# A change to a kernel

A Trainium2 kernel in raw Bass. Each change is traced through the code before it is run; then its result is given, and at the end why.

## The inputs

The reference program's inputs, by name, type and shape:

~~~text
x: float32 [6250, 256]
src: int32 [100000]
dst: int32 [100000]
edge_attr_16: float32 [100000, 16]
edge_attr_4: float32 [100000, 4]
L0_gnn_W_n: float32 [256, 256]
L0_gnn_attn_l: float32 [8, 32, 4]
L0_gnn_attn_r: float32 [8, 32, 4]
L0_gnn_attn_m: float32 [8, 16, 4]
L1_gnn_pW0: float32 [256, 256]
L1_gnn_pb0: float32 [256]
L1_gnn_lW0: float32 [256, 256]
L1_gnn_lb0: float32 [256]
L1_gnn_rW0: float32 [256, 256]
L1_gnn_pW1: float32 [256, 256]
L1_gnn_pb1: float32 [256]
L1_gnn_lW1: float32 [256, 256]
L1_gnn_lb1: float32 [256]
L1_gnn_rW1: float32 [256, 256]
L1_gnn_pW2: float32 [256, 256]
L1_gnn_pb2: float32 [256]
L1_gnn_lW2: float32 [256, 256]
L1_gnn_lb2: float32 [256]
L1_gnn_rW2: float32 [256, 256]
L1_gnn_ln_w: float32 [256]
L1_gnn_ln_b: float32 [256]
~~~

## The kernel

This version passes the check below. Parts that the changes do not touch are left out, as marked.

~~~python
import numpy as np
import concourse.bass as bass
from concourse import mybir
from contextlib import ExitStack
from itertools import count
fp32 = mybir.dt.float32
fp32r = mybir.dt.float32r
fp16 = mybir.dt.float16
int32 = mybir.dt.int32
uint8 = mybir.dt.uint8
ALU = mybir.AluOpType
ACT = mybir.ActivationFunctionType
# ... lines 13 to 15 left out
HEADS, HD, KINDS, FEATS = 8, 32, 4, 16
LAYERS = 3
BLOCKS = -(-N // P)
TILES = 7
# ... lines 20 to 22 left out
RING = 7
# ... lines 24 to 36 left out
HW = HD + 1
WIDE = HEADS * HW
# ... lines 39 to 109 left out
        self.sem, self.buffers = sem, buffers
    def done(self, n):
        return self.buffers + n + 1
# ... lines 113 to 117 left out
        sem = nc.alloc_semaphore(f"{name}_{key}")
# ... lines 119 to 132 left out
        sem = nc.alloc_semaphore(f"{name}_{key}")
# ... lines 134 to 148 left out
PREPARED = dict(
    zeroed=0, iota=0, dv=0, weights=None, left_in=None, right_in=None, edge_weights=None, indices=None, others=None,
# ... lines 151 to 153 left out
def prepare(nc, m, a, s, later):
# ... lines 155 to 164 left out
    with nc.Block(no_gpsimd_drain=True) as block:
        @block.gpsimd
        def _(pool):
# ... lines 168 to 172 left out
            for h in range(HEADS):
                pool.dma_start(m.attn_diag[h % 4 * HD:(h % 4 + 1) * HD, h // 4, HEADS * KINDS + h * KINDS:HEADS * KINDS + (h + 1) * KINDS],
                               a["L0_gnn_attn_r"][h]).then_inc(s["right_in"], 16)
            blanks = m.node_rows.rearrange("p k j c -> p (k j) c")[:, :, 0:WIDE].rearrange("p r (h c) -> p r h c", c=HW)
            nc.gpsimd.memset(blanks[:, :, :, HD], 0.0).then_inc(s["blank"].sem, 1)
# ... lines 178 to 231 left out
        def _(sp):
# ... lines 233 to 251 left out
            sp.dma_start(m.w_node[:, :, 0:D], a["L0_gnn_W_n"].rearrange("(k p) n -> p k n", p=P)).then_inc(s["weights"], 16)
# ... lines 253 to 266 left out
        def _(act):
            act.wait_ge(s["zeroed"].sem, 1)
            for h in range(HEADS):
                act.dma_start(m.attn_diag[h % 4 * HD:(h % 4 + 1) * HD, h // 4, h * KINDS:(h + 1) * KINDS],
# ... lines 271 to 276 left out
            def normed(n):
# ... lines 278 to 280 left out
                nc.scalar.activation(m.root[:, n, :], m.root[:, n, :], ACT.Relu,
                                     bias=m.shift[:, g, j:j + 1], scale=m.rstd[:, g, j:j + 1]).then_inc(s["h"].sem, 1)
# ... lines 283 to 307 left out
        def _(dve):
# ... lines 309 to 323 left out
            def evacuate(n):
# ... lines 325 to 328 left out
                nc.vector.tensor_copy(m.node_rows[:, n // GROUP % 2, n % GROUP, 0:WIDE].rearrange("p (h c) -> p h c", c=HW)[:, :, 0:HD],
                                      product(n)[:, 0:D].rearrange("p (h c) -> p h c", c=HD)).then_inc(s["evac"].sem, 1)
# ... lines 331 to 448 left out
        def _(pe):
# ... lines 450 to 470 left out
            pe.wait_ge(s["weights"], 16)
# ... lines 472 to 581 left out
def norm_apply(nc, act, m, s, rows, func, n):
    act.wait_ge(s["shift"].sem, s["shift"].done(n))
    act.wait_ge(s["h_free"].sem, s["h_free"].free(n))
    nc.scalar.activation(m.b_h[:], rows, func, bias=m.b_shift[:, 0:1], scale=m.b_rstd[:, 0:1]).then_inc(s["h"].sem, 1)
# ... lines 586 to 601 left out
class AttentionNodes:
# ... lines 603 to 633 left out
    def vector(nc, dve, m, s):
# ... lines 635 to 637 left out
        def second(n):
# ... lines 639 to 645 left out
            nc.vector.tensor_scalar(m.b_weight[:], heads[:, :, HD], 1.0e-30, None, ALU.max).then_inc(s["floors"].sem, 1)
# ... lines 647 to 652 left out
            nc.vector.tensor_tensor(m.b_o[:].rearrange("p (h c) -> p h c", c=HD), heads[:, :, 0:HD],
                                    m.b_weight[:, :, None].to_broadcast([P, HEADS, HD]), ALU.mult).then_inc(s["norm"].sem, 1)
# ... lines 655 to 672 left out
class LayerNodes:
# ... lines 674 to 746 left out
    def scalar(self, nc, act, m, s):
# ... lines 748 to 756 left out
        def second(n):
            if there(n):
                act.wait_ge(s["o"].sem, s["o"].done(n))
                nc.scalar.activation(m.b_ey[:], m.b_o[:], ACT.Square, accum_out=m.b_norm2[:, 0:1]).then_inc(s["norm2"].sem, 1)
                if not self.final:
                    act.wait_ge(s["inv_norm"].sem, s["inv_norm"].done(n))
                    act.wait_ge(s["htrans"].sem, s["htrans"].free(n))
                    nc.scalar.activation(m.b_h[:], m.b_o[:], ACT.Silu, scale=m.b_inv_norm[:, 0:1]).then_inc(s["h"].sem, 1)
# ... lines 765 to 822 left out
    before, slots = steps_done(q - 1) if q else DENSE_EARLY, len(TAKEN[q])
# ... lines 824 to 876 left out
LAYERED = dict(
    rows0=None, rows1=None, rows2=None, rows3=None, rows4=None, rows5=None, rows6=None, rows7=None, rows8=None, rows9=None,
    placed=0, places=None, onehot=0, summed=2, kept=2, flipped=2, merged=1, small0=None, small1=None, pair0=None,
# ... lines 880 to 882 left out
def layers(nc, m, a, block, s, stored):
# ... lines 884 to 893 left out
    def _(pool):
        for w in sweeps:
# ... lines 896 to 898 left out
            for v in range(w.chunk0 * DEPTH, (w.chunk0 + WORK) * DEPTH):
                k = v % QUADS
                if v >= QUADS:
                    pool.wait_ge(s["summed"].sem, s["summed"].done((v - QUADS) // DEPTH))
# ... lines 903 to 942 left out
    def _(pe):
# ... lines 944 to 955 left out
        def flip(w, q):
            u, rows = w.chunk0 + q, lanes_of(q) * LANE
            pe.wait_ge(s["kept"].sem, s["kept"].done(u))
# ... lines 959 to 1004 left out
        for w in sweeps:
# ... lines 1006 to 1009 left out
            def chunk(q):
                u = w.chunk0 + q
                def sums(r):
# ... lines 1013 to 1018 left out
                    if r == DEPTH - 1:
                        last.then_inc(s["summed"].sem, 1)
# ... lines 1021 to 1039 left out
                pe.wait_ge(s["onehot"].sem, s["onehot"].done(u))
                pe.wait_ge(s["kept"].sem, s["kept"].free(u))
# ... lines 1042 to 1053 left out
    def _(dve):
        def compare(w, q):
            u, tiles = w.chunk0 + q, chunk_tiles(q)
            dve.wait_ge(s["summed"].sem, s["summed"].free(u))
            at = tiles[0] - FIRST_TILE
            nc.vector.tensor_tensor(m.lane_hot[:, u % 2, 0:len(tiles), :], m.iota_row[:, None, 0:LANE].to_broadcast([P, len(tiles), LANE]),
                                    m.dst_at[:, at:at + len(tiles)][:, :, None].to_broadcast([P, len(tiles), LANE]),
                                    ALU.is_equal).then_inc(s["onehot"].sem, 1)
# ... lines 1062 to 1114 left out
        def finish(w, i):
# ... lines 1116 to 1129 left out
            dve.wait_ge(s[f"kept{i % 2}"], 16 * (i // 2 + 1))
# ... lines 1131 to 1173 left out
    def _(act):
        def keep(w, q):
            u = w.chunk0 + q
            act.wait_ge(s["summed"].sem, s["summed"].done(u))
            act.wait_ge(s["flipped"].sem, s["flipped"].free(u))
            rows = lanes_of(q) * LANE
            nc.scalar.activation(m.kept_sums[0:rows, u % 2, :], m.ps[0:rows, 6 + u % 2, 0:D], ACT.Copy).then_inc(s["kept"].sem, 1)
# ... lines 1181 to 1197 left out
        def x1_in(w, i):
# ... lines 1199 to 1204 left out
            act.dma_start(final_x[i % 2], block_rows(m.x1, w.block(i))).then_inc(s[f"kept{i % 2}"], 16)
# ... lines 1206 to 1209 left out
        def second(w, i):
            rows_out(w, i)
            x1_in(w, i + 1)
            message_out(w, i)
            if not w.there(i):
                return
            u = w.slot0 + i
            if not w.final:
                act.wait_ge(s["o"].sem, s["o"].done(u))
                nc.scalar.activation(m.b_ey[:], m.b_o[:], ACT.Square, accum_out=m.b_norm2[:, 0:1]).then_inc(s["norm2"].sem, 1)
                act.wait_ge(s["inv_norm"].sem, s["inv_norm"].done(u))
                act.wait_ge(s["htrans"].sem, s["htrans"].free(u))
                nc.scalar.activation(m.b_h[:], m.b_o[:], ACT.Silu, scale=m.b_inv_norm[:, 0:1]).then_inc(s["h"].sem, 1)
                return
            act.wait_ge(s["shift"].sem, s["shift"].done(i))
            if i >= 2:
                act.wait_ge(s[f"saved{i % 2}"], 16 * (i // 2))
            else:
                for parity in range(2):
                    act.wait_ge(s[f"put{parity}"], 16 * ((w.slot0 + 1 - parity) // 2))
            nc.scalar.activation(m.l_msg[:, i % 2, :], m.b_o[:], ACT.Identity, bias=m.b_shift[:, 0:1],
                                 scale=m.b_inv_norm[:, 0:1]).then_inc(s["h"].sem, 1)
        def turn(w, part):
            act.wait_ge(s["streamed"].sem, s["streamed"].done(w.step0 + (part + 1) * BLOCKS - 1))
            used = w.slot0 + (ORDER.index(PASS_AT[part] // P - 1) if part else ORDER.index(DENSE_BLOCKS - 1) - BLOCKS)
            if used >= 0:
                act.wait_ge(s["lmm"].sem, s["lmm"].done(used))
            cols = PASS_COLS[part]
            for k in range(2):
                last = nc.scalar.activation(m.agg_t[:, k, 0:cols], m.ps[:, 2 + k, 0:cols], ACT.Copy)
            last.then_inc(s["turned"].sem, 1)
        def cast(u):
            g, j = divmod(u, BUNCH)
            act.wait_ge(s[f"small{g % BUNCHES}"], 16 * (g // BUNCHES + 1))
            if u >= STREAM:
                act.wait_ge(s["streamed"].sem, s["streamed"].done(u - STREAM))
            cols = PASS_COLS[u % STEPS // BLOCKS]
            nc.scalar.activation(m.a_rows[:, u % STREAM, 0:cols].rearrange("p (k n) -> p k n", n=STRIPE),
                                 m.a_small[:, g % BUNCHES, 0:cols // STRIPE, j * STRIPE:(j + 1) * STRIPE], ACT.Copy).then_inc(s["cast"].sem, 1)
        ready = 0
        for w in sweeps:
            turns = 0
            x1_in(w, 0)
            def chunk(q):
                nonlocal turns, ready
                while ready < min(w.step0 + (steps_done(q - 1) if q else 0) + STREAM, LAYERS * STEPS):
                    cast(ready)
                    ready += 1
                if q < WORK - 1:
                    keep(w, q)
                for k, i in enumerate(w.slots_at(q)):
                    first(w, i)
                    while ready < min(w.step0 + combine_after(q, k) + STREAM, LAYERS * STEPS):
                        cast(ready)
                        ready += 1
                    second(w, i)
                if q == WORK - 1:
                    keep(w, q)
                if turns < PASSES and steps_done(q) >= (turns + 1) * BLOCKS:
                    turn(w, turns)
                    turns += 1
            w.walk(chunk, lambda i: first(w, i), lambda i: second(w, i))
        for parity in range(2):
            act.wait_ge(s[f"saved{parity}"], 16 * ((BLOCKS + 1 - parity) // 2))
SORTED = 8
STRIPE_AT = BLOCKS * D - 2 * BLOCKS * STRIPE // 4
STRIPE_BLOCKS = [STRIPE_AT // D, (STRIPE_AT + BLOCKS * STRIPE // 4) // D]
ATTENDED = dict(
    rows0=None, rows1=None, rows2=None, rows3=None, rows4=None, rows5=None, rows6=None, ends0=None, ends1=None, edges0=None,
    edges1=None, edges2=None, edges3=None, edges4=None, edges5=None, distance=0, oht=0, right=1, kinds=1, masked=0,
    scored=0, leaky=0, xt=1, bwd=0, mt=1, diff=1, expd=2, denoms=0, weighed=0, apart=0, onehot=0, shifted=0, summed=2, kept=2,
    store0=None, store1=None, sums=None, recips=0, norm=0, x1=0, stats=0, mv=0, newton=0, inv_norm=0, shift=0,
    h=0, x1_put=None, htrans=0, ht=0, proj=0, evac=0, relu=0, put=None, runs=None, sorting=0, picked=0, taken=0, marked=0, crossed=0, packed=0, built0=None, built1=None)
def attention(nc, m, a, block, s):
    featT = a["edge_attr_16"]
    mask = a["edge_attr_4"]
    ring_heads = [m.ring[:, k, :, 0:WIDE].rearrange("p t (h c) -> p t h c", c=HW) for k in range(RING)]
    loads = 4
    slot_at = {}
    for n in range(BLOCKS - 2):
        g, q = divmod(n + 2, GROUP)
        slot_at[SUPER * g + STARTS[q] + 3] = n
    slot_at[CHUNKS + 1], slot_at[CHUNKS + 2] = BLOCKS - 2, BLOCKS - 1
    assert len(slot_at) == BLOCKS and max(slot_at) == CHUNKS + 2
    steps = CHUNKS + 7
    def at_step(c, later):
        n = slot_at.get(c - later)
        return [] if n is None else [n]
    def stored(eng, chunks):
        for parity in range(2):
            eng.wait_ge(s[f"store{parity}"], 16 * ((chunks + 1 - parity) // 2))
    def edges_in(eng, c):
        eng.wait_ge(s[f"edges{c % EDGES}"], 16 * loads * (c // EDGES + 1))
    def rows_in(eng, c):
        eng.wait_ge(s[f"rows{c % RING}"], 16 * TILES * (c // RING + 1))
    def score_at(c):
        return HEADS + c % SLOTS * TILES * HEADS
    @block.gpsimd
    def _(pool):
        nc.gpsimd.iota(m.run_row, [[1, RUN_ROW]], base=0, channel_multiplier=0,
                       allow_small_or_imprecise_dtypes=True).then_inc(s["runs"], 1)
        for c in range(CHUNKS):
            if c >= RING:
                pool.wait_ge(s["summed"].sem, s["summed"].done(c - RING))
            gather_chunk(pool, m, s, c, c % RING, ROW, m.table0)
    @block.sync
    def _(sp):
        def load(c):
            k = c % EDGES
            if c >= EDGES:
                sp.wait_ge(s["right"].sem, s["right"].done(c - EDGES))
                sp.wait_ge(s["masked"].sem, s["masked"].done(c - EDGES))
                sp.wait_ge(s["bwd"].sem, s["bwd"].done(c - EDGES))
            first = window(sp, m, c)
            sem = s[f"edges{k}"]
            sp.dma_start(m.right[:, k, :], m.right_dram[bass.ds(first, P)]).then_inc(sem, 16)
            sp.dma_start(m.e_featT[:, k, :], featT[c:c + 1].rearrange("o f e -> (o f) e")).then_inc(sem, 16)
            sp.dma_start(m.e_mask[:, k, :], mask[c:c + 1].rearrange("o p n -> (o p) n")).then_inc(sem, 16)
            sp.dma_start(m.flags[:, k, :], bass.AP(tensor=m.flag_dram.tensor, offset=m.flag_dram.offset + c * CHUNK,
                                                   ap=[[P, TILES], [0, HEADS], [1, REACH + 1]])).then_inc(sem, 16)
        def load_ends(c):
            k = c % ENDS
            if c >= ENDS:
                sp.wait_ge(s["oht"].sem, s["oht"].done(c - ENDS))
            sp.dma_start(m.dst_bc[:, k, :], a["dst_edges"][c:c + 1].to_broadcast([P, CHUNK])).then_inc(s[f"ends{k}"], 16)
        def window_out(c):
            at = window(sp, m, c)
            if c:
                stored(sp, c)
            sp.wait_ge(s["kept"].sem, s["kept"].done(c))
            sp.dma_start(m.sums[bass.ds(at, P)], m.sums_out[:, c % 2, :]).then_inc(s[f"store{c % 2}"], 16)
        def sums_in(n):
            stored(sp, load_after(n) + 1)
            if n:
                sp.wait_ge(s["x1"].sem, s["x1"].done(n - 1))
            sp.dma_start(m.b_sums[:], block_rows(m.sums, n)).then_inc(s["sums"], 16)
            sp.dma_start(m.b_x[:], block_rows(a["x"], n)).then_inc(s["sums"], 16)
        def x1_out(n):
# ... lines 1348 to 1385 left out
    def _(pe):
# ... lines 1387 to 1406 left out
        def to_heads(c):
            if c + 1 < CHUNKS:
                pe.wait_ge(s["leaky"].sem, s["leaky"].done(c + 1))
            if c:
                pe.wait_ge(s["bwd"].sem, s["bwd"].done(c - 1))
# ... lines 1412 to 1415 left out
            last.then_inc(s["xt"].sem, 1)
        def to_edges(c):
            cols = TILES * HEADS
            pe.wait_ge(s["bwd"].sem, s["bwd"].done(c))
            nc.tensor.transpose(m.ps[:, 1, 512 - cols:512], m.seg_max, m.ident[0:cols, 0:cols]).then_inc(s["mt"].sem, 1)
        def sum_tiles(c, tiles):
# ... lines 1422 to 1424 left out
            if tiles[0] == 0:
                pe.wait_ge(s["denoms"].sem, s["denoms"].done(c))
                pe.wait_ge(s["weighed"].sem, s["weighed"].done(c))
                pe.wait_ge(s["onehot"].sem, s["onehot"].done(c))
                pe.wait_ge(s["kept"].sem, s["kept"].free(c))
# ... lines 1430 to 1434 left out
            if c:
                pe.wait_ge(s["kept"].sem, s["kept"].done(c - 1))
                pe.wait_ge(s["shifted"].sem, s["shifted"].done(c - 1))
                last = nc.tensor.matmul(m.ps[:, 6 + parity, 0:SUMC], m.shift_mat[:, parity, :], m.sums_out[:, 1 - parity, :],
                                        start=False, stop=True)
            last.then_inc(s["summed"].sem, 1)
# ... lines 1441 to 1482 left out
                kinds_of(c + 3)
            kind_tiles(c + 3, range(0, TILES))
            if 0 <= c + 1 < CHUNKS:
                to_heads(c + 1)
            if 0 <= c < CHUNKS:
                to_edges(c)
            if 0 <= c + 3 < CHUNKS:
                left_of(c + 3)
            for q in first_duo(c):
                cross(q)
            sum_tiles(c - 1, range(0, HELD))
            for q in later_duos(c):
                cross(q)
            sum_tiles(c - 1, range(HELD, TILES))
            if SORT_FROM < c <= SORT_FROM + 4:
                pick(c - SORT_FROM - 1)
            for n in at_step(c, 3):
                project(n)
            for n in at_step(c, 2):
                turn(n)
    @block.vector
    def _(dve):
        def score_of(c):
            k = c % EDGES
            at, cols = score_at(c), TILES * HEADS
            kinds4 = m.ps[:, 0, 0:TILES * 32].rearrange("p (t h n) -> p t h n", t=TILES, n=KINDS)
            prod4 = m.kinds.rearrange("p (t h n) -> p t h n", t=TILES, n=KINDS)
            mask4 = m.e_mask[:, k, :].rearrange("p (t n) -> p t n", n=KINDS)[:, :, None, :].to_broadcast([P, TILES, HEADS, KINDS])
            edges_in(dve, c)
            dve.wait_ge(s["kinds"].sem, s["kinds"].done(c))
            nc.vector.tensor_tensor(prod4, kinds4, mask4, ALU.mult).then_inc(s["masked"].sem, 1)
            dve.wait_ge(s["masked"].sem, s["masked"].done(c))
            nc.vector.tensor_reduce(m.score0, m.kinds.rearrange("p (f n) -> p f n", n=KINDS), AX.X, ALU.add).then_inc(s["scored"].sem, 1)
            dve.wait_ge(s["scored"].sem, c + max(0, c - 2) + 1)
            last = nc.vector.scalar_tensor_tensor(m.score[:, at:at + cols], m.score0, SLOPE, m.score0, ALU.mult, ALU.max)
            if c % SLOTS == 0:
                tile = m.score0[:, 0:HEADS]
                last = nc.vector.scalar_tensor_tensor(m.score[:, HEADS + SLOTS * cols:], tile, SLOPE, tile, ALU.mult, ALU.max)
            if c % SLOTS == SLOTS - 1:
                tile = m.score0[:, cols - HEADS:]
                last = nc.vector.scalar_tensor_tensor(m.score[:, 0:HEADS], tile, SLOPE, tile, ALU.mult, ALU.max)
            last.then_inc(s["leaky"].sem, 1)
            nc.vector.memset(m.ring[:, c % RING, :, WIDE:SUMC], 1.0)
        def run_maxima(c):
            k, cols = c % EDGES, TILES * HEADS
            edges_in(dve, c)
            dve.wait_ge(s["xt"].sem, s["xt"].done(c))
            forward = m.b_ey[0:cols, 0:REACH]
            nc.vector.tensor_tensor_scan(forward, m.flags[:, k, 0:REACH], m.ps[0:cols, 1, P - RUN:2 * P + RUN],
                                         -FAR, ALU.add, ALU.max).then_inc(s["scored"].sem, 1)
            dve.wait_ge(s["scored"].sem, min(c + 3, CHUNKS) + c + 1)
            nc.vector.tensor_tensor_scan(m.run_max[:, RUN:][:, ::-1], m.flags[:, k, RUN + 1:REACH + 1][:, ::-1],
                                         forward[:, RUN:][:, ::-1], -FAR, ALU.add, ALU.max).then_inc(s["bwd"].sem, 1)
        def below_max(c):
            at, cols = score_at(c), TILES * HEADS
            dve.wait_ge(s["mt"].sem, s["mt"].done(c))
            if c:
                dve.wait_ge(s["denoms"].sem, s["denoms"].done(c - 1))
            nc.vector.tensor_tensor(m.diff, m.score[:, at:at + cols], m.ps[:, 1, 512 - cols:512],
                                    ALU.subtract).then_inc(s["diff"].sem, 1)
        def shifting(c):
            if c >= 2:
                dve.wait_ge(s["summed"].sem, s["summed"].done(c - 2))
            nc.vector.tensor_scalar(m.shift_mat[:, c % 2, :], m.step[:], m.shift_by[:, c:c + 1], None,
                                    ALU.is_equal).then_inc(s["shifted"].sem, 1)
        def weigh(c):
            k = c % RING
            dve.wait_ge(s["expd"].sem, s["expd"].done(c))
            weights = m.weights[:, c % 2].rearrange("p (t h) -> p t h", h=HEADS)
            nc.vector.tensor_tensor(ring_heads[k][:, :, :, 0:HD], ring_heads[k][:, :, :, 0:HD],
                                    weights[:, :, :, None].to_broadcast([P, TILES, HEADS, HD]),
                                    ALU.mult).then_inc(s["weighed"].sem, 1)
        def sort_piece(piece):
            sorting = s["sorting"].sem
            if piece == 0:
                dve.wait_ge(s["runs"], 65)
                for rows, some in ((slice(0, P), slice(0, FULL)), (slice(0, LAST), slice(FULL, SORTS))):
                    last = nc.vector.tensor_copy(m.run_dst[rows, some, :], m.run_dst_i[rows, some, :])
                last.then_inc(sorting, 1)
                nc.vector.tensor_copy(m.cell_row, m.run_row[:, 0:CROSS])
                return
            if piece == 1:
                dve.wait_ge(sorting, 2)
                for rows, some in ((slice(0, P), slice(0, FULL)), (slice(0, LAST), slice(FULL, SORTS))):
                    nc.vector.tensor_scalar(m.run_low[rows, some], m.run_dst[rows, some, 0], 1.0 / WIN, None, ALU.mult)
                    last = nc.vector.tensor_scalar(m.run_high[rows, some], m.run_dst[rows, some, RUN_EDGES], 1.0 / WIN, None, ALU.mult)
                last.then_inc(sorting, 1)
                dve.wait_ge(sorting, 3)
                nc.vector.memset(m.run_low[0:1, 0:1], -1.0).then_inc(sorting, 1)
                dve.wait_ge(sorting, 4)
            halves = ((0, SORTS // 2), (SORTS // 2, SORTS))[piece - 1]
            for j in range(*halves):
                rows = slice(0, P if j < FULL else LAST)
                last = nc.vector.tensor_scalar(m.run_pick[rows, j, :], m.run_row[rows, 0:WINS], m.run_low[rows, j:j + 1], None, ALU.is_gt)
            last.then_inc(sorting, 1)
            dve.wait_ge(sorting, 3 + 2 * piece)
            for j in range(*halves):
                rows = slice(0, P if j < FULL else LAST)
                last = nc.vector.scalar_tensor_tensor(m.run_pick[rows, j, :], m.run_row[rows, 0:WINS], m.run_high[rows, j:j + 1],
                                                      m.run_pick[rows, j, :], ALU.is_le, ALU.mult)
            last.then_inc(sorting, 1)
        def take(part):
            kind, r = divmod(part, 2)
            found, sorting = m.ps[:, 3 + r, 0:WINS], s["sorting"].sem
            at = SORTED + 4 * part
            dve.wait_ge(s["picked"].sem, s["picked"].done(part))
            if kind == 0:
                nc.vector.scalar_tensor_tensor(m.run_some, m.run_row[:, 0:WINS], -float(WIN), found, ALU.mult, ALU.add).then_inc(sorting, 1)
                dve.wait_ge(sorting, at + 1)
                nc.vector.tensor_scalar(m.run_out, m.run_some, 0.0, SPARE, ALU.is_lt, ALU.mult).then_inc(sorting, 1)
                dve.wait_ge(sorting, at + 2)
                nc.vector.scalar_tensor_tensor(m.run_out, m.run_some, WIN - 0.5, m.run_out, ALU.is_gt, ALU.max).then_inc(sorting, 1)
                dve.wait_ge(sorting, at + 3)
                nc.vector.scalar_tensor_tensor(m.cell_at[:, r, :], m.run_out, SPARE, m.run_some, ALU.mult, ALU.add).then_inc(sorting, 1)
                dve.wait_ge(sorting, at + 4)
            else:
                nc.vector.tensor_copy(m.run_block_i, found).then_inc(sorting, 1)
                dve.wait_ge(sorting, at + 1)
                nc.vector.tensor_scalar(m.run_block_i, m.run_block_i, 7, None, ALU.logical_shift_right).then_inc(sorting, 1)
                dve.wait_ge(sorting, at + 2)
                nc.vector.tensor_copy(m.run_some, m.run_block_i).then_inc(sorting, 1)
                dve.wait_ge(sorting, at + 3)
                nc.vector.scalar_tensor_tensor(m.lane_of[:, r, :], m.run_some, -float(P), found, ALU.mult, ALU.add)
                nc.vector.scalar_tensor_tensor(m.cell_at[:, r, :], m.run_some, float(WIN), m.cell_at[:, r, :], ALU.mult, ALU.add).then_inc(sorting, 1)
                dve.wait_ge(sorting, at + 4)
            nc.vector.memset(m.run_mark, 0.0).then_inc(s["taken"].sem, 1)
        def mark(q):
            if q >= MARKS:
                dve.wait_ge(s["crossed"].sem, s["crossed"].done(q - MARKS))
            for i in range(2):
                for r in range(2):
                    w = 2 * q + i
                    nc.vector.tensor_scalar(m.cell_marks[:, q % MARKS, 2 * i + r, :], m.cell_row, m.cell_at[:, r, w:w + 1], None, ALU.is_equal)
                    last = nc.vector.tensor_scalar(m.lane_marks[:, q % MARKS, 2 * i + r, :], m.cell_row[:, 0:P], m.lane_of[:, r, w:w + 1],
                                                   None, ALU.is_equal)
            last.then_inc(s["marked"].sem, 1)
        def node(n):
            dve.wait_ge(s["sums"], 32 * n + 32)
            heads = m.b_sums[:, 0:WIDE].rearrange("p (h c) -> p h c", c=HW)
            nc.vector.tensor_scalar(m.b_degree[:], m.b_sums[:, WIDE:SUMC], 1.0, None, ALU.max)
            nc.vector.tensor_scalar(m.b_weight[:], heads[:, :, HD], 1.0e-30, None, ALU.max).then_inc(s["recips"].sem, 1)
            dve.wait_ge(s["recips"].sem, second_of(n) - 1)
            nc.vector.reciprocal(m.inv_deg[:, n:n + 1], m.b_degree[:])
            nc.vector.reciprocal(m.b_weight[:], m.b_weight[:]).then_inc(s["recips"].sem, 1)
            dve.wait_ge(s["recips"].sem, second_of(n))
            if n:
                dve.wait_ge(s["x1_put"], 16 * n)
                dve.wait_ge(s["h"].sem, s["h"].done(n - 1))
            nc.vector.tensor_tensor(m.b_o[:].rearrange("p (h c) -> p h c", c=HD), heads[:, :, 0:HD],
                                    m.b_weight[:, :, None].to_broadcast([P, HEADS, HD]), ALU.mult).then_inc(s["norm"].sem, 1)
            dve.wait_ge(s["norm"].sem, second_of(n) - 1)
            nc.vector.tensor_tensor(m.b_o[:], m.b_o[:], m.b_x[:], ALU.add).then_inc(s["x1"].sem, 1)
        def node_norm(n):
            dve.wait_ge(s["x1"].sem, s["x1"].done(n))
            norm_statistics(nc, dve, m, s, m.b_o[:], n)
            dve.wait_ge(s["mv"].sem, s["mv"].done(n))
            nc.vector.tensor_scalar(m.b_norm2[:], m.b_mv[:, 1:2], LN_EPS, None, ALU.add).then_inc(s["norm"].sem, 1)
            dve.wait_ge(s["norm"].sem, second_of(n))
            inverse_sqrt(nc, dve, m, s, n)
            dve.wait_ge(s["inv_norm"].sem, s["inv_norm"].done(n))
            nc.vector.scalar_tensor_tensor(m.b_shift[:], m.b_mv[:, 0:1], -1.0, m.b_inv_norm[:],
                                           ALU.mult, ALU.mult).then_inc(s["shift"].sem, 1)
        def biased(n):
            dve.wait_ge(s["proj"].sem, s["proj"].done(n))
            if n:
                dve.wait_ge(s["put"], 16 * n)
            nc.vector.tensor_tensor(m.b_msg[:], m.ps[:, 5, 0:D], m.bias[:, 0, 0:D], ALU.add)
            nc.vector.tensor_tensor(m.root[:, n, :], m.ps[:, 5, D:2 * D], m.bias[:, 0, D:2 * D], ALU.add).then_inc(s["evac"].sem, 1)
        nc.vector.memset(m.score, 0.0).then_inc(s["sorting"].sem, 1)
        dve.wait_ge(s["sorting"].sem, 1)
        for c in range(-4, steps):
            if 0 <= c - 1 < CHUNKS:
                below_max(c - 1)
            if 0 <= c + 2 < CHUNKS:
                score_of(c + 2)
            if 0 <= c < CHUNKS:
                run_maxima(c)
            if 0 <= c - 1 < CHUNKS:
                weigh(c - 1)
            if SORT_FROM - 2 <= c <= SORT_FROM:
                sort_piece(c - SORT_FROM + 2)
            if SORT_FROM + 1 < c <= SORT_FROM + 5:
                take(c - SORT_FROM - 2)
            for q in duos_at(c):
                mark(q)
            for n in at_step(c, 4):
                for buffer, block in enumerate(STRIPE_BLOCKS):
                    if n == block:
                        dve.wait_ge(s[f"built{buffer}"], 16 * stores_before(STRIPES, buffer))
                biased(n)
            for n in at_step(c, 1):
                node_norm(n)
            for n in at_step(c, 0):
                node(n)
            if 0 < c < CHUNKS:
                shifting(c)
    @block.scalar
    def _(act):
        def soften(c):
            act.wait_ge(s["diff"].sem, s["diff"].done(c))
            if c >= 2:
                act.wait_ge(s["weighed"].sem, s["weighed"].done(c - 2))
            nc.scalar.activation(m.weights[:, c % 2], m.diff, ACT.Exp, scale=1.0 / 3.0).then_inc(s["expd"].sem, 1)
            nc.scalar.activation(ring_heads[c % RING][:, :, :, HD], m.diff.rearrange("p (t h) -> p t h", h=HEADS), ACT.Exp,
                                 scale=1.0 / 3.0).then_inc(s["denoms"].sem, 1)
        def other_side(c):
            act.wait_ge(s[f"ends{c % ENDS}"], 16 * (c // ENDS + 1))
            if c:
                act.wait_ge(s["right"].sem, s["right"].done(c - 1))
            nc.scalar.activation(m.one_hotT, m.dst_bc[:, c % ENDS, :], ACT.Abs, bias=m.window_p[:, c:c + 1],
                                 scale=-1.0).then_inc(s["distance"].sem, 1)
            act.wait_ge(s["distance"].sem, s["distance"].done(c))
            nc.scalar.activation(m.one_hotT, m.one_hotT, ACT.Relu, bias=1.0, scale=-1.0).then_inc(s["oht"].sem, 1)
        def own_side(c):
            if c >= 2:
                act.wait_ge(s["summed"].sem, s["summed"].done(c - 2))
            for t in range(TILES):
                at = c * TILES + t
                last = nc.scalar.activation(m.one_hot[:, c % 2, t, :], m.iota_row[:, 0:P], ACT.Abs,
                                            bias=m.dst_rel[:, at:at + 1], scale=-1.0)
            last.then_inc(s["apart"].sem, 1)
            act.wait_ge(s["apart"].sem, s["apart"].done(c))
            nc.scalar.activation(m.one_hot[:, c % 2], m.one_hot[:, c % 2], ACT.Relu, bias=1.0, scale=-1.0).then_inc(s["onehot"].sem, 1)
        def keep(c):
            act.wait_ge(s["summed"].sem, s["summed"].done(c))
            if c >= 2:
                act.wait_ge(s[f"store{c % 2}"], 16 * (c // 2))
            nc.scalar.activation(m.sums_out[:, c % 2, :], m.ps[:, 6 + c % 2, 0:SUMC], ACT.Copy).then_inc(s["kept"].sem, 1)
        def normed(n):
            act.wait_ge(s["shift"].sem, s["shift"].done(n))
            if n:
                act.wait_ge(s["htrans"].sem, s["htrans"].done(n - 1))
            nc.scalar.activation(m.b_h[:], m.b_o[:], ACT.Relu, bias=m.b_shift[:, 0:1],
                                 scale=m.b_inv_norm[:, 0:1]).then_inc(s["h"].sem, 1)
        def turned(n):
            act.wait_ge(s["htrans"].sem, s["htrans"].done(n))
            if n:
                act.wait_ge(s["proj"].sem, s["proj"].done(n - 1))
            nc.scalar.activation(m.b_hT[:], m.turned_h, ACT.Copy).then_inc(s["ht"].sem, 1)
        def pack(q):
            stripe, place = divmod(q, STRIPE_DUOS)
            buffer = buffer_of(stripe)
            act.wait_ge(s["crossed"].sem, s["crossed"].done(q))
            if place == 0 and stores_before(stripe, buffer):
                act.wait_ge(s[f"built{buffer}"], 16 * stores_before(stripe, buffer))
            out = m.stripes[:, buffer, :].rearrange("p (b n) -> p b n", n=STRIPE)[:, :, 2 * WIN * place:2 * WIN * (place + 1)]
            nc.scalar.activation(out.rearrange("p b (i n) -> p i b n", i=2), m.ps[:, 3:5, 0:CROSS].rearrange("p i (b n) -> p i b n", n=WIN),
                                 ACT.Copy).then_inc(s["packed"].sem, 1)
            if place == STRIPE_DUOS - 1:
                act.wait_ge(s["packed"].sem, s["packed"].done(q))
                act.dma_start(m.adj[stripe], m.stripes[:, buffer, :]).then_inc(s[f"built{buffer}"], 16)
        def positive(n):
            act.wait_ge(s["evac"].sem, s["evac"].done(n))
            nc.scalar.activation(m.b_msg[:], m.b_msg[:], ACT.Relu).then_inc(s["relu"].sem, 1)
        for c in range(-4, steps):
            if 0 <= c - 1 < CHUNKS:
                soften(c - 1)
            for q in first_duo(c - 1):
                pack(q)
            if 0 <= c < CHUNKS:
                own_side(c)
            for q in later_duos(c - 1):
                pack(q)
            if 0 <= c - 2 < CHUNKS:
                keep(c - 2)
            for n in at_step(c, 3):
                turned(n)
            if 0 <= c + 4 < CHUNKS:
                other_side(c + 4)
            for n in at_step(c, 1):
# ... lines 1753 to 1755 left out
def any_tile(nc, m, a, name, cols, table, into, attend):
    stack, block, s = phase(nc, name, edges=None, edges_free=1, index=0, got=None, scores=0, sT=0, sTc=0, rowmax=0,
                            same=0, first=0, uniq=0, work=0, ready=0, put=None, summed=0, merged=0, expd=0)
    weigh = attend == "sum"
    tiles = CHUNKS * TILES
    with stack:
# ... lines 1762 to 1789 left out
        def _(pe):
            with pe.Fori(0, tiles) as t:
# ... lines 1792 to 1803 left out
                else:
                    pe.wait_ge(s["ready"].sem, s["ready"].done(t))
                    width = SUMC if weigh else D
                    nc.tensor.matmul(m.ps[:, 0, 0:width], m.g_same, m.g_rows[:, 0:width],
                                     start=True, stop=True).then_inc(s["summed"].sem, 1)
        @block.vector
        def _(dve):
            with dve.Fori(0, tiles) as t:
# ... lines 1812 to 1849 left out
                else:
                    if weigh:
# ... lines 1852 to 1856 left out
                        dve.wait_ge(s["expd"].sem, s["expd"].done(t))
                        heads = m.g_rows[:, 0:WIDE].rearrange("p (h c) -> p h c", c=HW)
                        link(nc.vector.tensor_tensor(heads[:, :, 0:HD], heads[:, :, 0:HD],
                                                     heads[:, :, HD:HW].to_broadcast([P, HEADS, HD]), ALU.mult))
                    nc.vector.memset(m.g_kinds, 0.0).then_inc(s["ready"].sem, 1)
                    dve.wait_ge(s["summed"].sem, s["summed"].done(t))
# ... lines 1863 to 1865 left out
        if weigh:
            @block.scalar
            def _(act):
                with act.Fori(0, tiles) as t:
                    act.wait_ge(s["first"].sem, s["first"].done(t))
                    nc.scalar.activation(m.g_rows[:, 0:WIDE].rearrange("p (h c) -> p h c", c=HW)[:, :, HD],
                                         m.g_score, ACT.Exp, scale=1.0 / 3.0).then_inc(s["expd"].sem, 1)
# ... lines 1873 to 1891 left out
def build(nc, a):
# ... lines 1893 to 1908 left out
    with ExitStack() as ctx:
# ... lines 1910 to 2015 left out
        m.odd_low = part(ring, CHUNKS * TILES)
        m.base_all = part(ring, PLACE_GROUPS * DEPTH)
        m.pair_first = part(ring, PAIRS, int32)
        m.pair = part(ring, PAIRED)
        m.place = m.base_all[:, PLACE_OFF:PLACE_OFF + PLACES]
        m.node_hT = part(ring, 6 * D).rearrange("p (j n) -> p j n", j=3)
        assert at[0] <= ring_cols
        attend_cols = CHUNK + ENDS * CHUNK + EDGES * P + REACH + EDGES * (REACH + 1 + TILES * KINDS + HEADS * KINDS) \
            + TILES * 32 + 2 * TILES * HEADS + SLOTS * TILES * HEADS + 2 * HEADS
        layer_cols = HELD_ROWS * D + 2 * HALF + 2 * WIDTH * LANE + 2 * VIEW + 2 * TURNED + 2 * D + PAIRED
        work = sb("attention_work", [P, max(attend_cols, layer_cols)])
        at[0] = 0
        m.one_hotT = part(work, CHUNK)
        m.dst_bc = part(work, ENDS * CHUNK, int32).rearrange("p (k e) -> p k e", k=ENDS)
        m.e_featT = part(work, EDGES * P)[0:TILES * FEATS].rearrange("p (k e) -> p k e", k=EDGES)
        m.run_max = part(work, REACH)[0:TILES * HEADS]
        m.seg_max = m.run_max[:, RUN:RUN + P]
        m.flags = part(work, EDGES * (REACH + 1))[0:TILES * HEADS].rearrange("p (k e) -> p k e", k=EDGES)
        m.e_mask = part(work, EDGES * TILES * KINDS).rearrange("p (k e) -> p k e", k=EDGES)
        m.right = part(work, EDGES * HEADS * KINDS).rearrange("p (k e) -> p k e", k=EDGES)
        m.kinds = part(work, TILES * 32)
        m.score0 = part(work, TILES * HEADS)
        m.score = part(work, SLOTS * TILES * HEADS + 2 * HEADS)
        m.diff = part(work, TILES * HEADS)
        at[0] = 0
        m.node_rows = part(work, 2 * GROUP * (ROW + 32)).rearrange("p (k j c) -> p k j c", k=2, c=ROW + 32)
        m.node_bn = part(work, BLOCKS * 6).rearrange("p (g j c) -> p g j c", g=GROUPS, c=6)
        assert at[0] <= max(attend_cols, layer_cols)
        at[0] = 0
        m.m_rows = part(work, HELD_ROWS * D).rearrange("p (k e) -> p k e", k=HELD_ROWS)
        m.agg_t = part(work, 2 * HALF).rearrange("p (k e) -> p k e", k=2)
        m.lane_hot = part(work, 2 * WIDTH * LANE).rearrange("p (k t n) -> p k t n", k=2, t=WIDTH)
        m.lane_put = part(work, 2 * VIEW).rearrange("p (k n) -> p k n", k=2)
        m.turned_sums = part(work, 2 * TURNED).rearrange("p (k n) -> p k n", k=2)
        m.l_msg = part(work, 2 * D).rearrange("p (k n) -> p k n", k=2)
        m.dst_at = part(work, PAIRED)
        assert at[0] == layer_cols
        at[0] = 0
        m.quad_ring = part(ring, QUADS * LANES * D).rearrange("p (k t c) -> p k t c", k=QUADS, t=LANES)
        m.kept_sums = part(ring, 2 * D).rearrange("p (k n) -> p k n", k=2)
        m.a_rows = nc.alloc_sbuf_tensor_at("count_rows", [P, STREAM, HALF], fp32r, offset=ring_at + 4 * at[0])
        at[0] += STREAM * HALF
        assert at[0] <= ring_cols
        high_at = -(-nc.sbuf_base // 32) * 32
        m.high = sb("high_rows", [P, SPLITS, D], fp32r)
        m.low = sb("low_rows", [P, SPLITS, D], fp32r)
        marks = 2 * MARKS * 4 * (P + CROSS)
        if marks > 2 * 4 * SPLITS * D:
            sb("marks_end", [P, (marks - 2 * 4 * SPLITS * D) // 4])
        assert marks <= nc.sbuf_base - high_at
        m.lane_marks = nc.alloc_sbuf_tensor_at("lane_marks", [P, MARKS, 4, P], fp16, offset=high_at)
        m.cell_marks = nc.alloc_sbuf_tensor_at("cell_marks", [P, MARKS, 4, CROSS], fp16, offset=high_at + 2 * MARKS * 4 * P)
        m.cell_row = sb("cell_row", [P, CROSS], fp16)[:]
        at[0] = 0
        m.g_scores = root[:, 0:CHUNKS * TILES * HEADS].rearrange("p (t h) -> p t h", h=HEADS)
        m.g_rows, m.g_old = part(work, ROW), part(work, SUMC)
        m.g_same, m.g_masked = part(work, P), part(work, P)
        m.g_dst_bc = part(work, P, int32)
        m.g_featT = part(work, P)[0:FEATS]
        m.g_scoreT = part(work, P)[0:HEADS]
        m.g_wide = part(work, HEADS * P).rearrange("p (h e) -> p h e", h=HEADS)
        m.g_mask, m.g_right, m.g_kinds = part(work, KINDS), part(work, 32), part(work, 32)
        m.g_score0, m.g_score, m.g_max = part(work, HEADS), part(work, HEADS), part(work, HEADS)
        m.g_src, m.g_dst, m.g_once = part(work, 1, int32), part(work, 1, int32), part(work, 1, int32)
# ... lines 2080 to 2086 stand in the diff
        prepare(nc, m, a, prepared, (attended, layered))
        nc.clear_and_free_semaphores(handles_of(prepared))
        irregular = nc.values_load(m.irregular[0:1, 0:1], min_val=0, max_val=3 * CHUNKS * CHUNK + P * 4 * CHUNKS)
        with nc.If(irregular < 1):
            with nc.Block(no_gpsimd_drain=True) as block:
                attention(nc, m, a, block, attended)
                layers(nc, m, a, block, layered, attended)
        with nc.Else():
            load_destinations(nc, m, a)
            any_start(nc, m, a, m.max_dram, HEADS, -FAR)
            any_tile(nc, m, a, "anymax", ROW, m.table0, m.max_dram, "max")
            any_start(nc, m, a, m.sums, SUMC, 0.0)
            any_tile(nc, m, a, "anysum", ROW, m.table0, m.sums, "sum")
            nodes_alone(nc, m, a, "attnodes", AttentionNodes)
            for l in range(LAYERS):
                any_start(nc, m, a, m.agg_dram, D, 0.0)
                load_destinations(nc, m, a)
                any_tile(nc, m, a, f"any{l}", D, m.tables[l], m.agg_dram, None)
                nodes_alone(nc, m, a, f"nodes{l}", LayerNodes(l))
        nc.clear_and_free_semaphores(handles_of(attended) + handles_of(layered))
        nc.all_engine_barrier()
def kernel(**inputs):
    import concourse.bacc as _bacc
    from concourse import mybir as _mybir
    from concourse.bass_utils import run_bass_kernel_spmd as _run
    rows = CHUNKS * CHUNK
    def padded(x, n, fill):
        x = np.asarray(x)
        out = np.full((n,) + x.shape[1:], fill, x.dtype)
        out[:x.shape[0]] = x
        return out
    floor = np.zeros((1, CHUNKS + 1), np.int32)
    for g in range(SUPERS):
        for q, start in enumerate(STARTS):
            floor[0, g * SUPER + start + 2] = (g * GROUP + q - DELAY + 2) * P
    arrays = {"chunk_floor": floor[:, 0:CHUNKS]}
    for name, value in inputs.items():
        value = np.asarray(value)
        if name == "x":
            arrays[name] = padded(value, BLOCKS * P, 0)
        elif name == "src":
            arrays[name] = padded(value, rows, 0).reshape(-1, P).T
        elif name == "dst":
            line = padded(value, rows, BLOCKS * P - 1)
            before = np.concatenate([np.full(1, -1, line.dtype), line[:-1]])
            arrays["dst_line"] = line.reshape(P, -1)
            arrays["dst_line_before"] = before.reshape(P, -1)
            arrays["dst_edges"] = line.reshape(CHUNKS, CHUNK)
            arrays["chunk_first"] = line[0::CHUNK].reshape(1, CHUNKS)
            arrays["chunk_last"] = line[CHUNK - 1::CHUNK].reshape(1, CHUNKS)
            arrays["dst"] = line.reshape(-1, P).T
        elif name == "edge_attr_16":
            arrays[name] = padded(value, rows, 0).reshape(CHUNKS, TILES, P, FEATS).transpose(0, 1, 3, 2).reshape(CHUNKS, TILES * FEATS, P)
            arrays["feat_tiles"] = padded(value, rows, 0).reshape(-1, P, FEATS).transpose(0, 2, 1)
        elif name == "edge_attr_4":
            arrays[name] = padded(value, rows, 0).reshape(CHUNKS, TILES, P, KINDS).transpose(0, 2, 1, 3).reshape(CHUNKS, P, TILES * KINDS)
            arrays["mask_tiles"] = padded(value, rows, 0).reshape(-1, P, KINDS)
        else:
            arrays[name] = value
    arrays = {f"in_{k}": np.ascontiguousarray(v) for k, v in arrays.items()}
    nc = _bacc.Bacc("TRN2", target_bir_lowering=False, num_devices=1)
    a = {k[3:]: nc.dram_tensor(k, v.shape, _mybir.dt.from_np(v.dtype), kind="ExternalInput").ap() for k, v in arrays.items()}
    a["out"] = nc.dram_tensor("out", (BLOCKS * P, D), _mybir.dt.float32, kind="ExternalOutput").ap()
    build(nc, a)
    r = _run(nc, [arrays], core_ids=[0])
    return r.results[0]["out"][:N]
~~~

## The check

Each version is built for the chip and then run in the instruction-level simulator with its race detector on. The run must end, and the outputs must be finite and agree with the reference within bounds. A version can fail by a data race, a semaphore race, a deadlock, NaN or inf, wrong values, a read of memory that it has not written, or a refusal by the build. The simulator fills memory that was never written with NaN and refuses most reads of bytes that still belong to an earlier tile.

## Change 1, to the kernel above

~~~diff
--- before.py
+++ after.py
@@ -2080,7 +2080,7 @@
         m.g_dstf, m.g_dups = part(work, 1), part(work, 1)
         m.dst_all = part(work, CHUNKS * TILES, int32)
         m.ps = ctx.enter_context(nc.psum_tensor("ps", [P, 8, 512], fp32))
-        m.weights = m.ps[:, 2, 0:2 * 64].rearrange("p (k e) -> p k e", k=2)[:, :, 0:TILES * HEADS]
+        m.weights = m.ps[:, 7, 288:288 + 2 * 64].rearrange("p (k e) -> p k e", k=2)[:, :, 0:TILES * HEADS]
         m.turned_h = m.ps[:, 5, 0:D]
         attended, layered = signals(nc, "attend", ATTENDED), signals(nc, "layers", LAYERED)
         prepared = signals(nc, "prepare", PREPARED)
~~~

### Trace

1. The diff has one hunk, at `m.weights`. The view moves from `m.ps[:, 2, 0:128]` to `m.ps[:, 7, 288:416]`, still split as `k=2` by 64 columns and cut to `TILES * HEADS` = 56. It touches PSUM banks 2 and 7. No semaphore, wait, shape or loop changes.

2. Space and legality. Slot 0 becomes columns 288..343 and slot 1 becomes 352..407. All lie below 512 and inside one 2 KiB bank. The dtype is fp32, ScalarE writes it (`nc.scalar.activation(m.weights[:, c % 2], m.diff, ACT.Exp, ...)`) and VectorE reads it in `weigh`. `weigh` has one PSUM tensor input and one SBUF input (`ring_heads`). The Trainium skill's PSUM page allows both accesses. Nothing is refused here.

3. Does it overlap other data of bank 7 byte for byte? `sum_tiles(c, ...)` writes `m.ps[:, 6 + parity, 0:SUMC]`, and `keep` reads `m.ps[:, 6 + c % 2, 0:SUMC]`. `WIDE` = 8 * 33 = 264. `SUMC` itself is defined on a line left out, but `m.b_degree[:]` is filled from `WIDE:SUMC` and then feeds the one-column `m.inv_deg[:, n:n + 1]`, which points to 265. The columns 0..264 and 288..407 are disjoint. A matmul that starts a group clears bits of the whole bank but not data, and the weights are never accumulated by TensorE, so the values survive.

4. Do the weights keep their own order between ScalarE and VectorE? `soften(c)` waits for `s["diff"].done(c)` and, from c = 2, for `weighed.done(c - 2)`. `weigh(c)` waits for `expd.done(c)`. On VectorE, `weigh(c)` stands in step c+1 and `below_max(c+1)` in step c+2, so `diff(c+1)` is signalled by a later operation of the same FIFO engine. These waits handle the slots themselves.

5. Bank 7 now has another user: TensorE writes it for every odd chunk. Is a weights write ordered with those matmuls? Take chunk 1. PE step 2 issues `to_heads(3)`, then `to_edges(2)`, which increments `mt` for 2, and afterwards `sum_tiles(1, range(0, HELD))` and `sum_tiles(1, range(HELD, TILES))`. The sums wait for `denoms.done(1)`, `weighed.done(1)`, `onehot.done(1)` and `kept.free(1)`, and target bank 6 + 1 = 7.

6. Meanwhile VectorE runs `weigh(1)` in step 2 and in step 3 `below_max(2)`. That waits only for `mt.done(2)`, which precedes the sums in PE order, and `denoms.done(1)`. It increments `diff` for 2. ScalarE in step 3 starts with `soften(2)`: `diff.done(2)`, `weighed.done(0)`, then the write to bank 7, columns 288..343.

7. Could another wait imply `summed.done(1)` first? ScalarE's `keep(1)`, which waits for `summed.done(1)`, is in step 3 after `soften(2)`. In step 2 it runs `keep(0)`, so only `summed.done(0)`. VectorE's `shifting(2)` in step 2 waits for `summed.done(0)`; `shifting(3)` comes after `below_max(2)`. ScalarE's `own_side(2)` waits for `summed.done(0)`. None reaches `summed.done(1)`. The lines missing from `sum_tiles` could add PE waits, but `soften(2)` is printed whole, and PE cannot wait there for `expd(2)` by any printed line.

8. So TensorE writing bank 7 for chunk 1 and ScalarE writing bank 7 for chunk 2 are both released with nothing between them. `weigh(2)` on VectorE follows with a read of bank 7, also without a wait for `summed.done(1)`. Both use all 128 partitions, hence all quadrants. The PSUM page states that such a pair raises a collision even at disjoint columns, so step 3 does not rescue it.

9. Middle and last trips. For c = 2 the sums go to bank 6, and `soften(3)` is harmless against them. For c = 3 the sums again use bank 7 while `soften(4)` writes there, so every odd chunk with a successor repeats the exposure. In addition `keep(1)` reads bank 7 on ScalarE after `soften(2)`, while `weigh(2)` reads the same bank on VectorE after `expd(2)`; nothing orders these two reads either. In the last odd chunk without a successor there is no next `soften`.

10. Deadlock or stale reads: no wait changed, and each slot is written before `weigh` reads it, so neither arises. `layers` also uses banks 6 and 7, but with weights no longer live.

11. Weighing: the sole fault is the unordered sharing of bank 7, first exposed at chunk 1's sums against `soften(2)`. The byte ranges are disjoint, so the remaining doubt is whether the check flags by bank. The forecast is a PSUM bank conflict.

Verdict before the run: it fails with a data race (chance of passing: 17 in 100).

### Result

The version failed with a data race.

~~~text
PsumBankConflict: PSUM bank conflict (core 0): Activation WRITE(ps) and the earlier PE WRITE(ps) both use PSUM bank 7, partitions 0-31, and nothing orders them: the earlier instruction is PE instruction #293 and engine Activation is only synchronized with PE instructions through #284.
Prior Instruction I-8603 :  PE Matmult wait:S[attend_shifted]>=1 out=[dt.float32@ps_set+3584:[[4096, 128], [1, 265]]] in=[dt.float32@sums_out_set:[[530, 128], [1, 265]], dt.float32@shift_mat_set+128:[[256, 128], [1, 128]]] start_tensor_calc=False stop_tensor_calc=True tile_size=(128, 128) tile_position=(0, 0)  update:S[attend_summed]++1
Current Instruction I-20123 : ACT Activation wait:S[attend_weighed]>=1 out=[dt.float32@ps_set+3872:[[4096, 128], [1, 56]]] in=[dt.float32@attention_work_set+5910:[[5966, 128], [1, 56]], 0, 0.3333333333333333, 0] func=ActivationFunctionType.Exp  update:S[attend_expd]++1
~~~

## Trying a fix

Steps 6 to 8 found it: `attend_shifted>=1` marks chunk 1's last matmul, at 3584 = 7 * 512; `attend_weighed>=1` marks `soften(2)`, at 3872 = 3584 + 288. Giving each slot the sums bank of its own parity uses waits already there.

~~~diff
--- before.py
+++ after.py
@@ -2081,5 +2081,5 @@
         m.dst_all = part(work, CHUNKS * TILES, int32)
         m.ps = ctx.enter_context(nc.psum_tensor("ps", [P, 8, 512], fp32))
-        m.weights = m.ps[:, 7, 288:288 + 2 * 64].rearrange("p (k e) -> p k e", k=2)[:, :, 0:TILES * HEADS]
+        m.weights = m.ps[:, 6:8, 288:288 + TILES * HEADS]
         m.turned_h = m.ps[:, 5, 0:D]
         attended, layered = signals(nc, "attend", ATTENDED), signals(nc, "layers", LAYERED)
~~~

Chunk c's weights now share a bank only with sums of its own parity. Those of c wait for `weighed.done(c)`; `soften(c + 2)` follows `own_side(c + 2)`, which waits for `summed.done(c)`, and `keep(c)` on ScalarE. `weigh(c + 2)` follows through `expd`. Columns 288 to 343 stay clear of 0 to 264, and no wait is added that could deadlock. The remaining risk is a left-out use of bank 6, which seems unlikely. Chance of passing: 90 in 100.

The patched version passed the check.

The run confirms that the check finds no conflict with even chunks' weights in bank 6 and odd chunks' in bank 7; it was not run on a chip. The patch cures the fault with no wait added. Bank 2 stays free of the weights, but even chunks leave bank 7 and take 56 columns of bank 6 instead. The two reads of step 9, `keep(1)` and `weigh(2)`, now fall in different banks.

## Why change 1 failed

The Trainium skill's PSUM page decides it: two engines must be kept apart by bank and quadrant, not by address. Before the change the weights lay in bank 2, which no other printed line of `attention` uses, so by the printed lines only ScalarE and VectorE had to be ordered there during `attention`. By the page, a chip is harmed if the accesses overlap in time: an error, and a ScalarE write mostly dropped.

The trace in hindsight. The forecast was right, by the true cause. Steps 5 to 8 decided it, naming the same pair as the message.

The result settles the doubt of step 11: the check does flag disjoint columns by bank. The column count of step 3 holds, as the `[1, 265]` of the message confirms.

Step 7 passes over `own_side(3)`, which waits for `summed.done(1)` ahead of `keep(1)`; it too stands after `soften(2)` in step 3, so the conclusion holds.

The second exposure of step 9, `keep(1)` reading beside `weigh(2)`, was not run by itself. In the patched version `weigh(2)` reads bank 6 while `keep(1)` reads bank 7, and `weigh(3)`, in the bank of `keep(1)`, follows it through `expd`.

To carry over. When a PSUM buffer moves into free columns of another bank, list every TensorE, ScalarE and VectorE access to that bank, at any column, in the 32-partition quadrants that the buffer covers, and find for each two accesses from different engines the waits that order them; disjoint columns do not separate them.
